# A change to a kernel

A Trainium2 kernel in raw Bass. Each change is traced through the code before it is run; then its result is given, and at the end why.

## The inputs

From the reference program:

~~~python
kernel_name = 'mk_decoder_postln_d1_seqx_r8_a974d6'
~~~

The reference program's inputs, by name, type and shape:

~~~text
x: float32 [4, 256, 256]
ctx_1024: float32 [4, 256, 128]
L0_attn_Wq: float32 [256, 256]
L0_attn_Wk: float32 [256, 256]
L0_attn_Wv: float32 [256, 256]
L0_attn_Wb: float32 [256, 16]
L0_attn_o_norm_weight: float32 [16]
L0_attn_Wo: float32 [256, 256]
L0_xattn_in_proj_w: float32 [256, 128]
L0_xattn_conv_w: float32 [256, 4]
L0_xattn_conv_b: float32 [256]
L0_xattn_x_proj_w: float32 [40, 256]
L0_xattn_dt_proj_w: float32 [256, 8]
L0_xattn_dt_proj_b: float32 [256]
L0_xattn_A_log: float32 [256, 16]
L0_xattn_D: float32 [256]
L0_ffn_shared_w1: float32 [2, 256, 176]
L0_ffn_shared_b1: float32 [2, 176]
L0_ffn_shared_w2: float32 [2, 176, 256]
L0_ffn_shared_b2: float32 [2, 256]
L0_ffn_routed_w1: float32 [16, 256, 176]
L0_ffn_routed_b1: float32 [16, 176]
L0_ffn_routed_w2: float32 [16, 176, 256]
L0_ffn_routed_b2: float32 [16, 256]
L0_ffn_centroids: float32 [16, 256]
L0_ffn_bias: float32 [16]
~~~

## The kernel

This version passes the check below. Parts that the changes do not touch are left out, as marked.

~~~python
from contextlib import ExitStack
import concourse.bass as bass
from concourse import mybir
F32 = mybir.dt.float32
BF16 = mybir.dt.bfloat16
F32R = mybir.dt.float32r
ALU = mybir.AluOpType
ACT = mybir.ActivationFunctionType
AX_X = mybir.AxisListType.X
P = 128
B, L, D = 4, 256, 256
T = B * L
KT = D // P
H, DH = 16, 16
HH = P // DH
C = 16
NC = L // C
W3 = 3 * C
CH = NC // 2
CLO = 2
BL = 2 * L
GB = 2
GT_ = GB * L
NG = B // GB
DM, DS, DC, DR = 128, 16, 4, 8
DI = 2 * DM
LP = L + DC - 1
NE, NSH, KR, DFF = 16, 2, 4, 176
NX = NE + NSH
FT = -(-NX * DFF // P)
FP = FT * P
EPS = 1e-5
LN2 = 0.6931471805599453
SCALE_LOG2 = 20
LN_EXP = "natural_log_exp_and_others"
HT = 2
TP = HT * DH
NT = P // TP
C_ID, C_BLK, C_E, C_MA, C_MP, C_BIAS = 0, 128, 256, 272, 288, 304
C_HM = C_BIAS + 6
C_HN = C_HM + HT
C_HE = C_HN + HT
BI_ONE, BI_EPS, BI_K, BI_Q, BI_TINY, BI_LESS = range(6)
C_ALL = C_HE + HT * C
TILE_K, TILE_KT, TILE_T, TILE_W = range(4)
TILE_U, TILE_S, TILE_G = TILE_K, TILE_KT, TILE_T
NREC = NC - 2
NITER = NG * DS
MID = 2
GATE_PARTS = 8
NT2 = NG * FT
HC = C // 2
PAD = C * C + C
NWS = 2
FREE = NSH * DFF // P
NHC = 4
RING = 8
HOP = 0.15
NBC = 3
BLOCK, FETCH = 256, 3.75
BEGIN = {1: ("act", "kn"), 2: ("act", "S1"), 3: ("act", "tile_t"), "dt": ("dve", "P3"), "scan": ("act", "kn")}
AHEAD = {("attention", 0): 30, ("attention", 1): 30, ("attention", 2): 50, ("attention", 3): 50, ("experts", 0): 160, ("experts", 1): -80, ("middle", 0): 50, ("middle", 1): 180, ("ssm", 0): 300, ("ssm", 1): -300, ("else", 0): 30}
SSM = ("decay0", "decay1", "dbu", "scan", "add", "padd", "sum", "bc")
MIDDLE = ("gate", "yT", "ynorm", "x3T", "split", *(f"gates{part}" for part in range(GATE_PARTS)))
EXPERTS = ("hid", "relu", "mul", "lo", "out", "wload")
OTHER = ("xe", "conv", "silu", "wb", "b", "beta_st", "dt_rows", "dtlo", "rows", "zero", "dt", "wraw", "whi", "wlo", "wst", "y_out", "sel",
         "b2", "fin", "nst", "nap", "outs")
def stage(name, i):
    if name in SSM:
        return "ssm", i // DS
    if name in MIDDLE:
        return "middle", i
    if name in EXPERTS:
        return "experts", i // FT
    return ("else", 0) if name in OTHER else ("attention", i)
class Plan:
    def __init__(self):
        self.ops, self.turns, self.ins = {}, {}, {}
        self.order = {e: [] for e in ("pe", "act", "dve", "pool", "sp")}
    def op(self, engine, name, which, us, after=(), takes=(), frees=(), lag=0.0, ins=0):
        key = (engine, name, which)
        self.ops[key] = (us, lag, [a for a in after if a], list(takes), list(frees))
        self.ins[key] = ins
        return key
    def play(self, fixed, begin):
        users, way = {k: [] for k in self.ops}, {}
        for k, (_, _, after, _, _) in self.ops.items():
# ... lines 88 to 105 left out
        done, open_ = {}, [k for k in self.ops if not left[k]]
        def choice(k):
            at = max([done[a] + HOP * (a[0] != k[0]) for a in self.ops[k][2]] + [engine[k[0]]])
            banks = []
            for key in self.ops[k][3]:
                name = key[0]
                if name in fixed:
                    b = fixed[name](key)
                    at = max(at, bank_at[b])
                else:
                    free = [b for b in sorted(ring) if b not in banks]
                    b = min(free, key=lambda b: bank_at[b])
                    at = max(at, bank_at[b])
                banks.append(b)
            return at, banks
        while open_:
            ways = {k: choice(k) for k in open_}
            k = min(open_, key=lambda k: (ways[k][0], -way[k] - AHEAD.get(stage(*k[1:]), 0)))
            at, banks = ways[k]
            us, lag, _, takes, frees = self.ops[k]
            open_.remove(k)
            self.order[k[0]].append(k[1:])
            now, left_ins = at + (us if not self.ins[k] else 0.0), self.ins[k]
            while left_ins:
                n = min(left_ins, BLOCK - in_block)
                now += us * n / self.ins[k]
                in_block += n
# ... lines 133 to 142 left out
            for key in frees:
                if key[0] == "bank":
                    ring.add(key[1])
                    bank_at[key[1]] = done[k]
                else:
                    bank_at[self.turns[key][0]] = done[k]
            for n in users[k]:
                left[n] -= 1
                if not left[n]:
                    open_.append(n)
        self.done = done
def attention(op, b, on, wo):
    if b in BEGIN:
        on = [*on, (*BEGIN[b], b - 1)]
    k = op("pe", "k", b, 1.9, on, takes=[("k", b)], ins=16)
    vt = op("dve", "vt", b, .8, [("act", "v", b), *([("pe", "UW1", b - 2)] if b >= 2 else [])])
    beta = op("sp", "beta", b, 2.0, [("sp", "beta_st", 0), *([("dve", "solve2", b - 2)] if b >= 2 else [])], lag=3.0)
    k = op("act", "k", b, .7, [k])
    ssk = op("pe", "ssk", b, 1.2, [k], takes=[("ssk", b)], ins=8)
    r = op("act", "kn", b, 1.5, [ssk, *wo], frees=[("ssk", b)])
    kn = op("dve", "kn", b, .8, [r], frees=[("k", b)])
    q = op("pe", "q", b, 1.9, [ssk], takes=[("q", b)], ins=16)
    q = op("act", "q", b, .7, [q, r])
    ssq = op("pe", "ssq", b, 1.2, [q], takes=[("ssq", b)], ins=8)
    qn = op("act", "qn", b, 1.5, [ssq, kn], frees=[("ssq", b)])
    qn = op("dve", "qn", b, .8, [qn], frees=[("q", b)])
    tile_k = op("act", "tile_k", b, 1.4, [kn])
    p, d, a = tile_k, qn, None
    for w in range(4):
        p = op("pe", f"P{w}", b, 1.5, [p, qn], takes=[(f"P{w}", b)], ins=128)
        d = op("dve", f"P{w}", b, .65, [p, d, beta])
        a = op("act", f"P{w}", b, .95, [d, a], frees=[(f"P{w}", b)])
    s = op("dve", "solve0", b, 7.5, [d])
    s = op("dve", "solve1", b, 6.4, [s])
    s = op("dve", "solve2", b, 1.9, [s, beta])
    tile_t = op("act", "tile_t", b, 1.4, [s])
    uw, w_, u_, gq, h_ = [], [], [], [], []
    for c in range(2):
        uw.append(op("pe", f"UW{c}", b, 1.9, [tile_t, a, vt, *uw], takes=[(f"UW{c}", b)], ins=256))
    for c in range(2):
        w_.append(op("dve", f"UW{c}", b, .9, [uw[c], *w_]))
        u_.append(op("act", f"UW{c}", b, .45, [w_[c], *u_], frees=[(f"UW{c}", b)]))
        p = op("pe", f"GQ{c}", b, 1.5, [w_[c], *gq], takes=[(f"GQ{c}", b)], ins=256)
        gq.append(op("dve", f"GQ{c}", b, 1.4, [p], frees=[(f"GQ{c}", b)]))
        h_.append(op("pe", f"H{c}", b, 1.4, [u_[c], *h_], takes=[(f"H{c}", b)], ins=256 if c == 0 else 224))
    tile_u = op("act", "tile_u", b, 1.4, [u_[1]])
    s = op("act", "H0", b, .25, [h_[0]])
    tile_s, base, o = [], [], []
    for c in range(1, NREC + 1):
        p = op("pe", f"S{c}", b, .4, [s, gq[c // CH], h_[c // CH]], ins=32)
        s = op("act", f"S{c}", b, .25, [p], frees=[(f"H{c // CH}", b)] * (c in (CH - 1, NREC)))
        if c in (CH - 1, NREC):
            tile_s.append(op("act", f"tile_s{c // CH}", b, .85, [s, h_[c // CH]]))
    for c in range(4):
        base.append(op("pe", f"base{c}", b, 1.05, [tile_u, *base], takes=[("O", b)] * (c == 0), ins=128))
    for c in range(2):
        o.append(op("pe", f"O{c}", b, 1.6, [base[3], tile_s[c], gq[1], *o], ins=224 + 32 * c))
    o = op("act", "O1", b, 1.25, [o[1]], frees=[("O", b)])
    ms = op("pe", "ms", b, 1.2, [o], takes=[("ms", b)])
    ms = op("act", "ms", b, 1.4, [ms], frees=[("ms", b)])
    on = op("dve", "on", b, .9, [ms])
    wo = op("pe", "wo", b, 2.0, [on], takes=[("wo", b)], ins=16)
    ln = op("dve", "ln", b, 2.1, [wo], frees=[("wo", b)])
    ln = op("act", "ln", b, .6, [ln])
    return on, wo, op("dve", "lnorm", b, 1.0, [ln])
def work():
    plan = Plan()
    op = plan.op
    xe, silu = [], []
# ... lines 212 to 214 left out
    for et in range(2):
# ... lines 216 to 224 left out
    p = op("pe", "b", 0, 3.6, [p], takes=[("b", 0), ("b", 1)], ins=16)
    beta = op("act", "b", 0, 3.8, [p, *v, silu[1]], frees=[("b", 0), ("b", 1)])
    op("sp", "beta_st", 0, .6, [beta], lag=2.6)
    dt = op("pe", "dt_rows", 0, 6.7, silu, takes=[("xdbl", 0), ("xdbl", 1)])
    dtlo = op("act", "dtlo", 0, 1.8, [dt, beta])
    rows = op("dve", "rows", 0, 1.4, [dtlo], frees=[("xdbl", 0), ("xdbl", 1)])
    kept = op("sp", "rows", 0, .3, [rows], lag=2.6)
    zero = op("dve", "zero", 0, .5, [rows])
    pe_, act_, dve_ = dtlo, dtlo, rows
    for et in range(2):
        pe_ = op("pe", "dt", et, 2.0, [pe_, (*BEGIN["dt"], 0)], takes=[("dt", et, 0), ("dt", et, 1)])
        act_ = op("act", "dt", et, 7.3, [pe_, dve_] if et else [pe_], frees=[("dt", et, 0), ("dt", et, 1)])
        dve_ = op("pool", "dt", et, 10.4, [act_, kept])
    staged = []
    for g in range(FT):
        r = op("sp", "wraw", g, .3, [staged[g - NWS][1] if g >= NWS else None, ("pool", "dbu", g)], lag=3.5)
        h = op("act", "whi", g, .62, [r])
        lo = op("pool", "wlo", g, 1.3, [h])
        staged.append((lo, op("sp", "wst", g, .3, [lo], lag=4.0)))
    on, wo, lnorm = {}, {}, {}
    for b in range(B):
        on[b], wo[b], lnorm[b] = attention(op, b, [on[b - 2]] if b >= 2 else [eye], [wo[b - 2]] if b >= 2 else [])
    add, scan, dbu, sums, y_out = {}, {}, {}, {}, []
    padd = {}
    for i in range(NITER):
        th, n = divmod(i, DS)
        bc = op("sp", "bc", i, .3, [kept, dbu.get(i - NBC), add.get(i - NBC), padd.get(i - NBC)], lag=3.2)
        decay = op("act", "decay0", i, .75, [dve_, zero, scan.get(i - 2)])
        decay = op("act", "decay1", i, .75, [decay])
        dbu[i] = op("pool", "dbu", i, 2.5, [bc, dve_, scan.get(i - 2)])
        scan[i] = op("dve", "scan", i, 2.4, [decay, dbu[i], (*BEGIN["scan"], 0) if i == 0 else None, sums.get(i - NHC)])
        add[i] = op("dve", "add", i, .7, [scan[i], bc])
        padd[i] = op("pool", "padd", i, 1.3, [scan[i], bc])
        sums[i] = op("pe", "sum", i, 2.05, [add[i], padd[i], sums.get(i - 1), *(y_out if n == 0 else [])],
                     takes=[("ysum", th, 0), ("ysum", th, 1)] * (n == 0), ins=8)
        if n == DS - 1:
            y_out = [op("dve", "y_out", th, 1.7, [sums[i], dve_],
                        frees=[("bank", 2), ("bank", 3)] if th == NG - 1 else [("ysum", th, 0), ("ysum", th, 1)])]
            y_done = y_out[0]
            if th == 0:
                y_first = y_done
    chain_end = [on[2], on[3]]
    sel = op("sp", "sel", 0, 1.0, chain_end, lag=4.0)
    outs, rel, lo_, hid, loads = {}, {}, {}, {}, {}
    normed, seq, out_seq = None, None, None
    mid_done = {}
    for th in range(NG):
        a = op("act", "gate", th, 3.9, [y_first if th == 0 else y_done, lnorm[2 * th], lnorm[2 * th + 1]])
        d = op("dve", "gate", th, 1.7, [a])
        p = op("pe", "yT", th, 2.0, [d], takes=[("yT", th, 0), ("yT", th, 1)])
        d = op("dve", "yT", th, 3.8, [p, normed], frees=[("yT", th, 0), ("yT", th, 1)])
        a = op("act", "yT", th, .6, [d])
        normed = d = op("dve", "ynorm", th, 2.0, [a])
        p = op("pe", "x3T", th, 2.0, [d], takes=[("x3T", th, 0), ("x3T", th, 1)])
        a3 = op("act", "x3T", th, 1.4, [p], frees=[("x3T", th, 0), ("x3T", th, 1)])
        a = op("act", "split", th, 1.1, [a3, *chain_end])
        split = op("dve", "split", th, 1.3, [a])
# ... lines 282 to 284 left out
        for part in range(1, 6):
# ... lines 286 to 300 left out
        fin = op("dve", "fin", th, 2.0, [p], frees=[("out", th, 0), ("out", th, 1)])
        mid_done[th + 10] = fin
    for th in range(NG):
# ... lines 304 to 310 left out
PLAN = work()
def decoder_layer(nc, x_tok_d, x_t_d, ctx_t_d, wqkvb_d, onorm_d, wo_d, inproj_d, convw_d, convb_d, xproj_d,
                  dtproj_d, dtb_d, alog_d, dskip_d, w12_d, b1_d, b2_d, cent_d, ebias_d, const_d,
                  sel_d, lmask_d, out_d):
    turns, order = PLAN.turns, PLAN.order
    v_order = [which for name, which in order["act"] if name == "v"]
    scr_w = nc.dram_tensor("scr_w", (FT, P, 2, 2 * D), F32).ap()
    scr_x = nc.dram_tensor("scr_x", (2 * DS, T), F32).ap()
    scr_b = nc.dram_tensor("scr_b", (B, HH, BL), F32).ap()
    with ExitStack() as ctx:
        def sb(name, shape, dt=F32):
            return ctx.enter_context(nc.sbuf_tensor(name, shape, dt))
        def sem(name):
            return ctx.enter_context(nc.semaphore(name))
        def sems(name, n=2):
            return [sem(f"{name}{i}") for i in range(n)]
        bank = [ctx.enter_context(nc.psum_tensor(f"bank{i}", [P, 512], F32)) for i in range(8)]
# ... lines 328 to 350 left out
        ln_r = [sb(f"ln_r{g}", [P, 4]) for g in range(3)]
        b1 = sb("b1", [P, FT])
        cent = sb("cent", [P, KT, NE])
        ebias = sb("ebias", [P, NE])
        sig = sb("sig", [P, 4, NE])
        sc = sb("sc", [P, 4, NE])
        rank = sb("rank", [P, 4, NE])
        gsum = sb("gsum", [P, 4])
        g96 = sb("g96", [P, 4, 96])
        lmask = sb("lmask", [P, NE * NE])
        arena_s = sb("arena_s", [P, 8 * GT_])
        arena_h = sb("arena_h", [P, 2 * NHC * GT_])
        bc = sb("bc", [P, NBC, 2, GT_])
        du = sb("du", [P, 2, T])
        delta = sb("delta", [P, 2, T])
        u = sb("u", [P, 2, T])
        layer = ctx.enter_context(ExitStack())
        def sb_of_layer(name, shape, dt=F32):
            return layer.enter_context(nc.sbuf_tensor(name, shape, dt))
        tiles = [[sb_of_layer(f"tiles{x}_{k}", [P, 2, 2, CH, HT, DH]) for k in range(4)] for x in range(2)]
# ... lines 371 to 380 left out
        sel = sb_of_layer("sel", [96, FP], BF16)
        b2 = sb_of_layer("b2", [NX, D])
        def w1_tile(i, part, kt):
            return w_ring[:, i % RING, part, P * kt:P * kt + P]
        def w2_tile(i, part):
            return w_ring[:, i % RING, part, D:2 * D]
        ident = const[:, C_ID:C_ID + P]
        blk = const[:, C_BLK:C_BLK + P]
        eye16 = const[:, C_E:C_E + C]
        mask_a = const[:, C_MA:C_MA + C]
        mask_p = const[:, C_MP:C_MP + C]
        head_mask = const[:, C_HM:C_HM + HT]
        head_minus = const[:, C_HN:C_HN + HT]
        head_eye = const[:, C_HE:C_HE + HT * C].rearrange("p (g n) -> p g n", g=HT)
        def bias_col(i):
            return const[:, C_BIAS + i:C_BIAS + i + 1]
        xpad = arena_s[:, 0:2 * B * LP].rearrange("p (e b l) -> p e b l", e=2, b=B)
        ctxT = arena_s[:, 2 * B * LP:2 * B * LP + T]
        dA = arena_s[:, 0:4 * GT_].rearrange("p (k n) -> p k n", k=2)
        dBu = arena_s[:, 4 * GT_:8 * GT_].rearrange("p (k n) -> p k n", k=2)
        sp_z = arena_h[:, 0:T]
        sp_w = arena_h[:, T:2 * T]
        sp_l = arena_h[:, 2 * T:3 * T]
        inproj = arena_h[:, 2 * T:2 * T + DI]
        xproj = arena_h[:, 2 * T + DI:2 * T + DI + 2 * 104].rearrange("p (e n) -> p e n", e=2)
        hst = [arena_h[:, 2 * GT_ * k:2 * GT_ * (k + 1)] for k in range(NHC)]
        rows, dtlo = du[0:2 * DS, 0, :], du[:, 1, :]
        def hcn(t):
            return t.rearrange("p (h c n) -> p h c n", h=2, c=NC)
        def hjn(t):
            return t.rearrange("p (h c n) -> p h c n", h=2, c=CH)
        def hcg(x):
            return tiles[x][TILE_K][:, :, :, :, :, :].rearrange("p a h c g n -> p (a h c) g n").rearrange("p (h c) g n -> p h c g n", h=2)
        def csn(t):
            return t.rearrange("p (c q) -> p c q", c=CLO)[:, :, 0:C * C].rearrange("p c (s n) -> p c s n", s=C)
        def flat(t):
            return t[:, :, :, :].rearrange("p h c n -> p (h c n)")
# ... lines 418 to 429 left out
        s_kept = sems("s_kept", NWS)
# ... lines 431 to 435 left out
        s_full = sems("s_full", 8)
# ... lines 437 to 450 left out
        s_dve = sem("s_dve")
        s_dA0 = sem("s_dA0")
        s_dA = sem("s_dA")
        s_scan = sem("s_scan")
        s_dbu = sem("s_dbu")
        s_hc = sem("s_hc")
        s_hcp = sem("s_hcp")
        s_summed = sem("s_summed")
# ... lines 459 to 505 left out
        LD_SSM, LD_C, LD_ATT, LD_SEL = 8 * 16, 3 * 16, 3 * 16, 2 * 16
        def part(name):
            return slice(CH * int(name[-1]), CH * int(name[-1]) + CH)
        @block.sync
        def _(sp):
            def load(dst, src, s):
                sp.dma_start(dst, src).then_inc(s, 16)
# ... lines 513 to 526 left out
            def read(key):
                b_, n = turns[key]
                sp.wait_ge(s_full[b_], n + 1)
            def keep_beta():
                sp.wait_ge(s_sig, NG)
                for th in range(NG):
                    for half in range(2):
                        sp.dma_start(scr_b[GB * th:GB * th + GB, :, L * half:L * half + L].rearrange("b h l -> h b l"),
                                     at_g[th][HH * half:HH * half + HH, :].rearrange("h (b l) -> h b l", b=GB)).then_inc(s_bst, 16)
            def spread_beta(b):
                x, n = b % 2, b // 2
                if b == 0:
                    sp.wait_ge(s_bst, 16 * 4)
                if n:
                    sp.wait_ge(s_at[x], 4 * n)
                    sp.wait_ge(s_turned[x], n)
                for h in range(HH):
                    sp.dma_start(beta_kc[x][DH * h:DH * h + DH, :], scr_b[b, h, :].partition_broadcast(DH)).then_inc(s_beta[x], 16)
                for q in range(HH // 2):
                    sp.dma_start(binst[x][32 * q:32 * q + 32, :].rearrange("p (g j) -> p g j", g=2),
                                 scr_b[b, 2 * q:2 * q + 2, :].rearrange("g (p j) -> p g j", j=C)).then_inc(s_binst[x], 16)
            def keep_rows():
                sp.wait_ge(s_rows, NG)
                sp.dma_start(scr_x, rows).then_inc(s_xkept, 16)
            def spread_rows(i):
                th, n = divmod(i, DS)
                if i == 0:
                    sp.wait_ge(s_xkept, 16)
                    sp.wait_ge(s_u, 2)
                if i >= NBC:
                    sp.wait_ge(s_dbu, i - NBC + 1)
                    sp.wait_ge(s_hc, i - NBC + 1)
                    sp.wait_ge(s_hcp, i - NBC + 1)
                sp.dma_start(bc[:, i % NBC, :, :],
                             scr_x.rearrange("(k n) t -> n k t", k=2)[n, :, GT_ * th:GT_ * th + GT_].partition_broadcast(P)).then_inc(s_bc[i % NBC], 16)
            def fetch_raw(g):
                if g >= NWS:
                    sp.wait_ge(s_kept[g % NWS], 16 * (g // NWS))
                sp.dma_start(w_hl[g % NWS][:, 1, :].bitcast(F32), w12_d[g]).then_inc(s_raw[g % NWS], 16)
            def keep(g):
                sp.wait_ge(s_wlo, g + 1)
                sp.dma_start(scr_w[g], w_hl[g % NWS][:, :, :].bitcast(F32)).then_inc(s_kept[g % NWS], 16)
            def fetch(i):
                if i == 0:
                    for s in range(NWS):
                        sp.wait_ge(s_kept[s], 16 * ((FT - 1 - s) // NWS + 1))
                if i < RING:
                    read(("O", B - 2))
                    read(("O", B - 1))
                    for x in range(2):
                        sp.wait_ge(s_on[x], 2)
                else:
                    sp.wait_ge(s_hguse, i - RING + 1)
                sp.dma_start(w_ring[:, i % RING, :, :].bitcast(F32), scr_w[i % FT]).then_inc(s_wld[i % RING], 16)
            def fetch_sel():
                for x in range(2):
                    sp.wait_ge(s_on[x], 2)
                load(sel[:, :], sel_d, s_ld_sel)
                load(b2[:, :], b2_d, s_ld_sel)
            def give_out(th):
                for n in range(4 * th, 4 * th + 4):
                    sp.wait_ge(s_last, n + 1)
                    sp.dma_start(out_d[P * n:P * (n + 1), :], xres[:, n, :]).then_inc(s_out, 16)
            for name, which in order["sp"]:
                if name == "beta_st":
                    keep_beta()
                elif name == "beta":
# ... lines 594 to 610 left out
        def _(pool):
# ... lines 612 to 618 left out
            def link(ins):
                chain[0] += 1
                ins.then_inc(s_pool, 1)
                pool.wait_ge(s_pool, chain[0])
            def softplus(et):
                pool.wait_ge(s_sp, et + 1)
                link(pool.tensor_tensor(sp_w, sp_w, sp_z, ALU.subtract))
                link(pool.tensor_tensor(sp_l, sp_l, sp_w, ALU.subtract))
                link(pool.tensor_tensor(delta[:, et, :], delta[:, et, :], sp_l, ALU.add))
                pool.nop().then_inc(s_spf, 1)
                pool.nop().then_inc(s_delta, 1)
                if et == 0:
                    pool.wait_ge(s_xkept, 16)
                pool.tensor_tensor(du[:, et, :], delta[:, et, :], u[:, et, :], ALU.mult).then_inc(s_du, 1)
            def split_lo(g):
                pool.wait_ge(s_whi, g + 1)
                w = w_hl[g % NWS]
                pool.tensor_tensor(w[:, 1, :], w[:, 1, :].bitcast(F32), w[:, 0, :], ALU.subtract).then_inc(s_wlo, 1)
            def inputs(i):
                th = i // DS
                if i == 0:
                    pool.wait_ge(s_du, 2)
                pool.wait_ge(s_bc[i % NBC], 16 * (i // NBC + 1))
                if i >= 2:
                    pool.wait_ge(s_scan, i - 1)
                pool.tensor_tensor(dBu[:, i % 2, :].rearrange("p (e t) -> p e t", e=2), du[:, :, GT_ * th:GT_ * th + GT_],
                                   bc[:, i % NBC, 0, :].unsqueeze(1).broadcast_to([P, 2, GT_]), ALU.mult).then_inc(s_dbu, 1)
            def add_states(i):
                pool.wait_ge(s_bc[i % NBC], 16 * (i // NBC + 1))
                pool.wait_ge(s_scan, i + 1)
                h = hst[i % NHC][:, GT_:2 * GT_]
                pool.tensor_tensor(h, h, bc[:, i % NBC, 1, :], ALU.mult).then_inc(s_hcp, 1)
            def hidden_lo(i):
                pool.wait_ge(s_hghi, i + 1)
                pool.tensor_tensor(hg_lo[i % 2][:, :], hrel[:, i % 2, :], hg_hi[i % 2][:, :], ALU.subtract).then_inc(s_hglo, 1)
# ... lines 654 to 665 left out
        def _(pe):
            def fill(key):
                b_, n = turns[key]
                if n:
                    pe.wait_ge(s_free[b_], n)
                return bank[b_]
            def filled(key, mm):
                mm.then_inc(s_full[turns[key][0]], 1)
            def conv_input(i):
                et, th = divmod(i, 2)
                pe.wait_ge(s_ld_ssm, LD_SSM)
                k = ("xe", i)
                filled(k, pe.matmul(fill(k)[:, :], inproj[:, P * et:P * et + P],
                                    ctxT[:, GT_ * th:GT_ * th + GT_], start=True, stop=True))
            def dt_rows():
                pe.wait_ge(s_u, 2)
                for th in range(NG):
                    k = ("xdbl", th)
                    o = fill(k)
                    for et in range(2):
                        mm = pe.matmul(o[0:104, :], xproj[:, et, :], u[:, et, GT_ * th:GT_ * th + GT_],
                                       start=(et == 0), stop=(et == 1))
                    filled(k, mm)
            def betas():
                pe.wait_ge(s_ld_c, LD_C)
                for th in range(NG):
                    k = ("b", th)
                    o = fill(k)
                    for kt in range(KT):
                        mm = pe.matmul(o[0:H, :], wqkvb[:, kt, 3 * D:3 * D + H], xT[:, kt, GT_ * th:GT_ * th + GT_],
                                       start=(kt == 0), stop=(kt == KT - 1))
                    filled(k, mm)
            def dt_all(et):
                pe.wait_ge(s_dtlo, NG)
                for th in range(NG):
                    k = ("dt", et, th)
                    filled(k, pe.matmul(fill(k)[:, :], dtproj[96:96 + DR, P * et:P * et + P],
                                        dtlo[96:96 + DR, GT_ * th:GT_ * th + GT_], start=True, stop=True))
            def sum_states(i):
                th, n = divmod(i, DS)
                pe.wait_ge(s_hc, i + 1)
                pe.wait_ge(s_hcp, i + 1)
                for et in range(2):
                    k = ("ysum", th, et)
                    o = fill(k) if n == 0 else bank[turns[k][0]]
                    mm = pe.matmul(o[:, :], ident, hst[i % NHC][:, GT_ * et:GT_ * et + GT_], start=(n == 0), stop=(n == DS - 1))
                    if n == DS - 1:
                        filled(k, mm)
                if n < DS - 1:
                    mm.then_inc(s_summed, 1)
            def products(o, at, x, k, half, c, moving, start, stop):
                for t in range(NT):
                    r = slice(TP * t, TP * t + TP)
                    w = hcg(x)[r, half, c, :, :] if k == TILE_K else tiles[x][k][r, c // CH, half, c % CH, :, :]
                    mm = pe.matmul(o[r, at], w.rearrange("p g n -> p (g n)"), moving[r],
                                   start=start, stop=stop, skip_group_check=True)
                return mm
# ... lines 723 to 836 left out
            def y_rows(th):
                for bb in range(GB):
                    k = ("yT", th, bb)
                    o = fill(k)
                    pe.wait_ge(s_ys, GB * th + bb + 1)
                    for lt in range(2):
                        for et in range(2):
                            at = GT_ * th + L * bb + P * lt
                            mm = pe.transpose(o[:, D * lt + P * et:D * lt + P * et + P], u[:, et, at:at + P], ident)
                    filled(k, mm)
            def x3_columns(th):
                for n in range(2):
                    k = ("x3T", th, n)
                    o = fill(k)
                    pe.wait_ge(s_x3, 4 * th + 2 * n + 2)
                    for kt in range(KT):
                        for lt in range(2):
                            at = L * kt + P * lt
                            mm = pe.transpose(o[:, at:at + P], xres[:, 4 * th + 2 * n + lt, P * kt:P * kt + P], ident)
                    filled(k, mm)
            def gates(th, part):
                if part == 0:
                    if th == 0:
# ... lines 860 to 894 left out
            def out_bank(th, tt):
                return bank[turns[("out", th, tt // 2)][0]][:, D * (tt % 2):D * (tt % 2) + D]
# ... lines 897 to 911 left out
            def output_bias(th):
                for tt in range(4):
                    mm = pe.matmul(out_bank(th, tt), gT[th][0:NX, P * tt:P * tt + P], b2[:, :], start=False, stop=True,
                                   skip_group_check=True)
                    if tt % 2:
                        filled(("out", th, tt // 2), mm)
# ... lines 918 to 943 left out
        def _(act):
            chain = [0]
            def link(ins):
                chain[0] += 1
                ins.then_inc(s_act, 1)
                act.wait_ge(s_act, chain[0])
            def take(key):
                b_, n = turns[key]
                act.wait_ge(s_full[b_], n + 1)
                return bank[b_]
            def free(key):
                act.nop().then_inc(s_free[turns[key][0]], 1)
            def signal(ins, s, count, key):
                ins.then_inc(s, 1)
                act.wait_ge(s, count)
                free(key)
            def conv_rows(i):
                et, th = divmod(i, 2)
                k = ("xe", i)
                o = take(k)
                link(act.activation(xpad[:, et, GB * th:GB * th + GB, DC - 1:LP],
                                    o[:, :].rearrange("p (b l) -> p b l", b=GB), ACT.Copy))
                free(k)
                act.nop().then_inc(s_xpad, 1)
            def betas():
                for th in range(NG):
                    k = ("b", th)
                    signal(act.activation(at_g[th][0:H, :], take(k)[0:H, :], ACT.Sigmoid), s_sig, th + 1, k)
                nc.scalar.preload_act_table_set(LN_EXP)
            def silu(et):
                act.wait_ge(s_conv, et + 1)
                act.activation(u[:, et, :], u[:, et, :], ACT.Silu).then_inc(s_u, 1)
            def dt_rows():
                link(act.activation(negA[:, :, :], alog[:, :, :], ACT.Exp))
                link(act.activation(negA[:, :, :], negA[:, :, :], ACT.Copy, scale=-1.0))
                for th in range(NG):
                    o = take(("xdbl", th))
                    act.activation(dtlo[96:96 + DR, GT_ * th:GT_ * th + GT_], o[96:96 + DR, :], ACT.Copy).then_inc(s_dtlo, 1)
            def softplus(et):
                if et:
# ... lines 984 to 995 left out
            def decays(i, et):
                th, n = divmod(i, DS)
                if i >= 2:
                    act.wait_ge(s_scan, i - 1)
                else:
                    act.wait_ge(s_delta, 2)
                    act.wait_ge(s_dA0, 2)
                o = dA[:, i % 2, GT_ * et:GT_ * et + GT_].rearrange("p (b l) -> p b l", b=GB)[:, :, 1:L]
                src = delta[:, et, GT_ * th:GT_ * th + GT_].rearrange("p (b l) -> p b l", b=GB)[:, :, 1:L]
                act.activation(o, src, ACT.Exp, scale=negA[:, et, n:n + 1]).then_inc(s_dA, 1)
            def spread(x, kind, src, done):
                for g in range(HT):
                    act.activation(tiles[x][kind][:, :, :, :, g, :], hcn(src[:, :]).rearrange("p h (a c) n -> p a h c n", a=2), ACT.Copy,
                                   scale=head_mask[:, g:g + 1]).then_inc(done[x], 1)
# ... lines 1010 to 1031 left out
                if name == "tile_k":
# ... lines 1033 to 1047 left out
                if name == "tile_t":
# ... lines 1049 to 1055 left out
                if name == "tile_u":
# ... lines 1057 to 1092 left out
            def rstd(g):
                norms[g] += 1
                act.wait_ge(s_var[g], norms[g])
                link(act.activation(ln_r[g][:, :], ln_mv[g][:, :, 1], ACT.Ln, bias=bias_col(BI_EPS)))
                act.activation(ln_r[g][:, :], ln_r[g][:, :], ACT.Exp, scale=-0.5).then_inc(s_rstd[g], 1)
            def gate(th):
                act.wait_ge(s_yout, 2 * (th + 1))
                for bb in range(GB):
                    b = GB * th + bb
                    act.wait_ge(s_x2[b], 2)
                    act.activation(delta[:, :, L * b:L * b + L], xres[:, 2 * b:2 * b + 2, :], ACT.Silu).then_inc(s_z, 1)
                nc.scalar.preload_act_table_set(LN_EXP)
            def x3_columns(th):
                for n in range(2):
                    k = ("x3T", th, n)
                    o = take(k)[:, :].rearrange("p (k t) -> p k t", k=KT)
                    at = GT_ * th + L * n
                    signal(act.activation(xT[:, :, at:at + L], o, ACT.Copy),
                           s_x3T, 2 * th + n + 1, k)
            def split_x3(th):
                act.activation(x_hl[th][:, 0, :, :], xT[:, :, GT_ * th:GT_ * th + GT_], ACT.Copy).then_inc(s_xhi, 1)
            def gates(th, part):
                if part == 0:
                    if th == 0:
                        act.wait_ge(s_ld_small, 80)
                    k = ("score", th)
                    o = take(k)
                    signal(act.activation(sig[:, :, :], o[:, 0:4 * NE].rearrange("p (t e) -> p t e", t=4), ACT.Sigmoid),
                           s_sige, th + 1, k)
                    nc.scalar.preload_act_table_set(LN_EXP)
                if part == GATE_PARTS - 2:
                    act.activation(gT[th], take(("gT", th))[0:32, :], ACT.Copy).then_inc(s_gT, 1)
            def split_hi(g):
                act.wait_ge(s_raw[g % NWS], 16 * (g // NWS + 1))
                w = w_hl[g % NWS]
                act.activation(w[:, 0, :], w[:, 1, :].bitcast(F32), ACT.Copy).then_inc(s_whi, 1)
            def hidden_relu(i):
                k = ("h", i)
                o = take(k)
                if i >= 2:
                    act.wait_ge(s_hglo, i - 1)
                signal(act.activation(hrel[:, i % 2, :], o[:, :], ACT.Relu, bias=b1[:, i % FT:i % FT + 1]),
                       s_rel, i + 1, k)
# ... lines 1136 to 1165 left out
        def _(dve):
            chain = [0]
            def link(ins):
                chain[0] += 1
                ins.then_inc(s_dve, 1)
                dve.wait_ge(s_dve, chain[0])
            def take(key):
                b_, n = turns[key]
                dve.wait_ge(s_full[b_], n + 1)
                return bank[b_]
            def free(key):
                dve.nop().then_inc(s_free[turns[key][0]], 1)
            def signal(ins, s, count, key):
                ins.then_inc(s, 1)
                dve.wait_ge(s, count)
                free(key)
# ... lines 1182 to 1196 left out
            def norm_apply(g, first, tiles, done):
                dve.wait_ge(s_rstd[g], norms[g])
                for tt in range(tiles):
                    dve.tensor_scalar(xres[:, first + tt, :], xres[:, first + tt, :], ln_mv[g][:, tt, 0:1],
                                      ln_r[g][:, tt:tt + 1], ALU.subtract, ALU.mult).then_inc(done, 1)
            def conv(et):
                dve.wait_ge(s_ld_ssm, LD_SSM)
                dve.wait_ge(s_pad, 1)
                dve.wait_ge(s_xpad, 2 * et + 2)
                v = u[:, et, :].rearrange("p (b l) -> p b l", b=B)
                link(dve.tensor_scalar(v, xpad[:, et, :, 0:L], convw[:, et, 0:1], convb[:, et:et + 1], ALU.mult, ALU.add))
                for k in range(1, DC):
                    ins = dve.scalar_tensor_tensor(out=v, in0=xpad[:, et, :, k:k + L], scalar=convw[:, et, k:k + 1],
                                                   in1=v, op0=ALU.mult, op1=ALU.add)
                    if k < DC - 1:
                        link(ins)
                ins.then_inc(s_conv, 1)
            def constants():
                dve.wait_ge(s_ld_c, LD_C)
                for x in range(2):
                    dve.tensor_copy(qke[x][:, :, :, 2 * C:W3].rearrange("p h c n -> p (h c) n"),
                                    eye16.unsqueeze(1).broadcast_to([P, 2 * NC, C])).then_inc(s_eye, 1)
            def row_copies():
                for th in range(NG):
                    k = ("xdbl", th)
                    o = take(k)
                    dve.wait_ge(s_dtlo, th + 1)
                    signal(dve.tensor_copy(rows[:, GT_ * th:GT_ * th + GT_], o[0:2 * DS, :]), s_rows, th + 1, k)
            def begin():
                for k in range(2):
                    v = dA[:, k, :].rearrange("p (n l) -> p n l", l=L)[:, :, 0:1]
                    dve.memset(v, 0.0).then_inc(s_dA0, 1)
                dve.wait_ge(s_dA0, 2)
            def scan(i):
                dve.wait_ge(s_dA, 2 * (i + 1))
                dve.wait_ge(s_dbu, i + 1)
                if i >= NHC:
                    th, n = divmod(i - NHC, DS)
                    if n < DS - 1:
                        dve.wait_ge(s_summed, i - NHC + 1 - th)
                    else:
                        for et in range(2):
                            take(("ysum", th, et))
                link(dve.tensor_tensor_scan(hst[i % NHC], dA[:, i % 2, :], dBu[:, i % 2, :], 0.0, ALU.mult, ALU.add))
                dve.nop().then_inc(s_scan, 1)
            def add_states(i):
                dve.wait_ge(s_bc[i % NBC], 16 * (i // NBC + 1))
                h = hst[i % NHC][:, 0:GT_]
                link(dve.tensor_tensor(h, h, bc[:, i % NBC, 1, :], ALU.mult))
                dve.nop().then_inc(s_hc, 1)
            def y_out(th):
                if th == 0:
                    dve.wait_ge(s_ld_small, 80)
                c_ = slice(GT_ * th, GT_ * th + GT_)
                for et in range(2):
                    k = ("ysum", th, et)
                    o = take(k)
                    signal(dve.scalar_tensor_tensor(out=u[:, et, c_], in0=u[:, et, c_], scalar=dskip[:, et:et + 1],
                                                    in1=o[:, :], op0=ALU.mult, op1=ALU.add), s_yout, 2 * th + et + 1, k)
            def solve(b, stage):
                x, n = b % 2, b // 2
                a_c, t_c = csn(a_own[x][:, :]), csn(tt_s[x][:, :])
                two = [tmp_o[x][:, :].rearrange("p (s t r) -> p s t r", s=HC, t=HC), sq[x][:, :].rearrange("p (s t r) -> p s t r", s=HC, t=HC)]
                def block(t, i, j):
                    return t[:, :, HC * i:HC * i + HC, HC * j:HC * j + HC]
# ... lines 1262 to 1276 left out
                if stage == 1:
                    y = block(a_c, 1, 0)
                    for left, right, to, sign in ((block(a_c, 0, 1), block(t_c, 1, 1), y, False),
                                                  (block(t_c, 0, 0), y, block(t_c, 0, 1), True)):
                        for c in range(CLO):
                            dve.tensor_tensor(two[c], left[:, c, :, :].unsqueeze(2).broadcast_to([P, HC, HC, HC]),
                                              right[:, c, :, :].rearrange("p r t -> p t r").unsqueeze(1).broadcast_to([P, HC, HC, HC]),
                                              ALU.mult).then_inc(s_dve, 1)
                        for c in range(CLO):
                            chain[0] += 1
# ... lines 1287 to 1298 left out
            def step(name, b):
# ... lines 1300 to 1317 left out
                if name[0] == "P":
# ... lines 1319 to 1321 left out
                    dve.tensor_tensor(vkp[x][:, half, cs, 2 * C:W3], o[:, :, 0:C],
                                      mask_p.unsqueeze(1).broadcast_to([P, CH, C]), ALU.mult).then_inc(s_dve, 1)
                    chain[0] += 1
                    dve.wait_ge(s_beta[x], 16 * HH * (n + 1))
                    dve.tensor_tensor(hcn(at_g[x][:, :])[:, half, cs, :], o[:, :, C:2 * C],
                                      hcn(beta_kc[x][:, :])[:, half, cs, :], ALU.mult).then_inc(s_at[x], 1)
                if name[:5] == "solve":
                    solve(b, int(name[5]))
                if name[:2] == "UW":
                    o = take(k)[:, :].rearrange("p (m n) -> p m n", m=NC)[:, :, C:2 * C]
                    dve.tensor_tensor(tiles[x][TILE_W][:, int(name[2]), :, :, :, :].rearrange("p h c g n -> p (h c) g n"),
                                      o.unsqueeze(2).broadcast_to([P, NC, HT, C]),
                                      head_mask.unsqueeze(1).unsqueeze(3).broadcast_to([P, NC, HT, C]), ALU.mult).then_inc(s_tile_w[x], 1)
                if name[:2] == "GQ":
                    o = hjn(take(k)[:, :])
                    for g in range(HT):
                        dve.scalar_tensor_tensor(out=tiles[x][TILE_G][:, int(name[2]), :, :, g, :].rearrange("p h c n -> p (h c) n"),
                                                 in0=o[:, :, :, 0:C].rearrange("p h c n -> p (h c) n"), scalar=head_minus[:, g:g + 1],
                                                 in1=head_eye[:, g:g + 1, :].broadcast_to([P, NC, C]),
                                                 op0=ALU.mult, op1=ALU.add).then_inc(s_gq[x], 1)
                    q = qke[x][:, :, part(name), 0:C]
                    signal(dve.tensor_tensor(q, q, o[:, :, :, C:2 * C], ALU.subtract),
                           s_gq[x], (HT + 1) * (2 * n + int(name[2]) + 1), k)
                if name == "on":
# ... lines 1346 to 1351 left out
                    dve.scalar_tensor_tensor(out=v, in0=v, scalar=onorm[:, 0:1], in1=k_uv[x][:, :],
                                             op0=ALU.mult, op1=ALU.mult).then_inc(s_on[x], 1)
                if name == "ln":
                    k = ("wo", b)
# ... lines 1356 to 1359 left out
                if name == "lnorm":
                    norm_apply(x, 2 * b, 2, s_x2[b])
            def gate(th):
                dve.wait_ge(s_yout, 2 * (th + 1))
                for bb in range(GB):
                    b = GB * th + bb
                    dve.wait_ge(s_x2[b], 2)
                    dve.wait_ge(s_z, b + 1)
                    yv = u[:, :, L * b:L * b + L]
                    dve.tensor_tensor(yv, yv, delta[:, :, L * b:L * b + L], ALU.mult).then_inc(s_ys, 1)
            def y_rows(th):
                for n in range(2):
                    k = ("yT", th, n)
                    x = xres[:, 4 * th + 2 * n:4 * th + 2 * n + 2, :]
                    link(dve.tensor_tensor(x, x, take(k)[:, :].rearrange("p (t d) -> p t d", t=2), ALU.add))
                    free(k)
                norm_stats(MID, 4 * th, 4)
            def split_x3(th):
                dve.wait_ge(s_xhi, th + 1)
                dve.tensor_tensor(x_hl[th][:, 1, :, :], xT[:, :, GT_ * th:GT_ * th + GT_], x_hl[th][:, 0, :, :],
                                  ALU.subtract).then_inc(s_xlo, 1)
            def gates(th, part):
                rk0, rk1 = rk
                ge = rk0.rearrange("p (t e j) -> p t e j", t=4, e=NE)
# ... lines 1384 to 1429 left out
            def hidden_gated(i):
                dve.wait_ge(s_rel, i + 1)
                h = hrel[:, i % 2, :]
                if i % FT >= FREE:
                    k = ("G", i)
                    link(dve.tensor_tensor(h, h, take(k)[:, :], ALU.mult))
                    free(k)
                if i >= 2:
                    dve.wait_ge(s_hguse, i - 1)
                dve.tensor_copy(hg_hi[i % 2][:, :], h).then_inc(s_hghi, 1)
            def add_experts(th):
                for tt in range(4):
                    k = ("out", th, tt // 2)
                    o = take(k)[:, D * (tt % 2):D * (tt % 2) + D]
                    link(dve.scalar_tensor_tensor(out=xres[:, 4 * th + tt, :], in0=xres[:, 4 * th + tt, :], scalar=2.0,
                                                  in1=o, op0=ALU.mult, op1=ALU.add))
                    if tt % 2:
                        free(k)
# ... lines 1448 to 1482 left out
_OUTS = [((4, 256, 256), "float32")]
def kernel(**inputs):
# ... lines 1485 to 1493 left out
    def side_by_side(shared, routed):
        return np.concatenate([shared, routed], axis=0)
# ... lines 1496 to 1505 left out
    b2 = side_by_side(v["L0_ffn_shared_b2"], v["L0_ffn_routed_b2"])
# ... lines 1507 to 1525 left out
    lmask = np.tile((np.arange(NE)[None, :] < np.arange(NE)[:, None]).reshape(1, -1), (P, 1)).astype(np.float32)
    sel = (np.arange(96)[:, None] % 32 == np.arange(FP)[None, :] // DFF).astype(ml_dtypes.bfloat16)
    arrays = {
# ... lines 1529 to 1532 left out
        "onorm": np.tile(v["L0_attn_o_norm_weight"], HH).reshape(P, 1),
# ... lines 1534 to 1553 left out
    args = [nc.dram_tensor(k, a.shape, mybir.dt.from_np(a.dtype), kind="ExternalInput").ap() for k, a in arrays.items()]
    out = nc.dram_tensor("out_0", (T, D), F32, kind="ExternalOutput").ap()
# ... lines 1556 to 1559 left out
~~~

## The check

Each version is built for the chip and then run in the instruction-level simulator with its race detector on. The run must end, and the outputs must be finite and agree with the reference within bounds. A version can fail by a data race, a semaphore race, a deadlock, NaN or inf, wrong values, a read of memory that it has not written, or a refusal by the build. The simulator fills memory that was never written with NaN and refuses most reads of bytes that still belong to an earlier tile.

## Change 1, to the kernel above

~~~diff
--- before.py
+++ after.py
@@ -53,26 +53,11 @@
 PAD = C * C + C
 NWS = 2
 FREE = NSH * DFF // P
-NHC = 4
+NHC = 5
 RING = 8
 HOP = 0.15
-NBC = 3
+NBC = 4
 BLOCK, FETCH = 256, 3.75
-BEGIN = {1: ("act", "kn"), 2: ("act", "S1"), 3: ("act", "tile_t"), "dt": ("dve", "P3"), "scan": ("act", "kn")}
-AHEAD = {("attention", 0): 30, ("attention", 1): 30, ("attention", 2): 50, ("attention", 3): 50, ("experts", 0): 160, ("experts", 1): -80, ("middle", 0): 50, ("middle", 1): 180, ("ssm", 0): 300, ("ssm", 1): -300, ("else", 0): 30}
-SSM = ("decay0", "decay1", "dbu", "scan", "add", "padd", "sum", "bc")
-MIDDLE = ("gate", "yT", "ynorm", "x3T", "split", *(f"gates{part}" for part in range(GATE_PARTS)))
-EXPERTS = ("hid", "relu", "mul", "lo", "out", "wload")
-OTHER = ("xe", "conv", "silu", "wb", "b", "beta_st", "dt_rows", "dtlo", "rows", "zero", "dt", "wraw", "whi", "wlo", "wst", "y_out", "sel",
-         "b2", "fin", "nst", "nap", "outs")
-def stage(name, i):
-    if name in SSM:
-        return "ssm", i // DS
-    if name in MIDDLE:
-        return "middle", i
-    if name in EXPERTS:
-        return "experts", i // FT
-    return ("else", 0) if name in OTHER else ("attention", i)
 class Plan:
     def __init__(self):
         self.ops, self.turns, self.ins = {}, {}, {}
@@ -120,7 +105,7 @@
             return at, banks
         while open_:
             ways = {k: choice(k) for k in open_}
-            k = min(open_, key=lambda k: (ways[k][0], -way[k] - AHEAD.get(stage(*k[1:]), 0)))
+            k = min(open_, key=lambda k: (ways[k][0], -way[k]))
             at, banks = ways[k]
             us, lag, _, takes, frees = self.ops[k]
             open_.remove(k)
@@ -152,8 +137,8 @@
                     open_.append(n)
         self.done = done
 def attention(op, b, on, wo):
-    if b in BEGIN:
-        on = [*on, (*BEGIN[b], b - 1)]
+    if b % 2:
+        on = [*on, ("act", "tile_u", b - 1)]
     k = op("pe", "k", b, 1.9, on, takes=[("k", b)], ins=16)
     vt = op("dve", "vt", b, .8, [("act", "v", b), *([("pe", "UW1", b - 2)] if b >= 2 else [])])
     beta = op("sp", "beta", b, 2.0, [("sp", "beta_st", 0), *([("dve", "solve2", b - 2)] if b >= 2 else [])], lag=3.0)
@@ -232,7 +217,7 @@
     zero = op("dve", "zero", 0, .5, [rows])
     pe_, act_, dve_ = dtlo, dtlo, rows
     for et in range(2):
-        pe_ = op("pe", "dt", et, 2.0, [pe_, (*BEGIN["dt"], 0)], takes=[("dt", et, 0), ("dt", et, 1)])
+        pe_ = op("pe", "dt", et, 2.0, [pe_, ("act", "tile_k", 0)], takes=[("dt", et, 0), ("dt", et, 1)])
         act_ = op("act", "dt", et, 7.3, [pe_, dve_] if et else [pe_], frees=[("dt", et, 0), ("dt", et, 1)])
         dve_ = op("pool", "dt", et, 10.4, [act_, kept])
     staged = []
@@ -248,11 +233,11 @@
     padd = {}
     for i in range(NITER):
         th, n = divmod(i, DS)
-        bc = op("sp", "bc", i, .3, [kept, dbu.get(i - NBC), add.get(i - NBC), padd.get(i - NBC)], lag=3.2)
+        bc = op("sp", "bc", i, .3, [kept, dbu.get(i - NBC), add.get(i - NBC), padd.get(i - NBC)], lag=4.5)
         decay = op("act", "decay0", i, .75, [dve_, zero, scan.get(i - 2)])
         decay = op("act", "decay1", i, .75, [decay])
-        dbu[i] = op("pool", "dbu", i, 2.5, [bc, dve_, scan.get(i - 2)])
-        scan[i] = op("dve", "scan", i, 2.4, [decay, dbu[i], (*BEGIN["scan"], 0) if i == 0 else None, sums.get(i - NHC)])
+        dbu[i] = op("pool", "dbu", i, 2.5, [bc, dve_, sums.get(i - NHC)])
+        scan[i] = op("dve", "scan", i, 2.4, [decay, dbu[i]])
         add[i] = op("dve", "add", i, .7, [scan[i], bc])
         padd[i] = op("pool", "padd", i, 1.3, [scan[i], bc])
         sums[i] = op("pe", "sum", i, 2.05, [add[i], padd[i], sums.get(i - 1), *(y_out if n == 0 else [])],
@@ -358,7 +343,7 @@
         gsum = sb("gsum", [P, 4])
         g96 = sb("g96", [P, 4, 96])
         lmask = sb("lmask", [P, NE * NE])
-        arena_s = sb("arena_s", [P, 8 * GT_])
+        arena_s = sb("arena_s", [P, 2 * B * LP])
         arena_h = sb("arena_h", [P, 2 * NHC * GT_])
         bc = sb("bc", [P, NBC, 2, GT_])
         du = sb("du", [P, 2, T])
@@ -395,9 +380,8 @@
         def bias_col(i):
             return const[:, C_BIAS + i:C_BIAS + i + 1]
         xpad = arena_s[:, 0:2 * B * LP].rearrange("p (e b l) -> p e b l", e=2, b=B)
-        ctxT = arena_s[:, 2 * B * LP:2 * B * LP + T]
+        ctxT = bc[:, NBC - 1, :, :].rearrange("p k n -> p (k n)")
         dA = arena_s[:, 0:4 * GT_].rearrange("p (k n) -> p k n", k=2)
-        dBu = arena_s[:, 4 * GT_:8 * GT_].rearrange("p (k n) -> p k n", k=2)
         sp_z = arena_h[:, 0:T]
         sp_w = arena_h[:, T:2 * T]
         sp_l = arena_h[:, 2 * T:3 * T]
@@ -639,9 +623,15 @@
                 if i == 0:
                     pool.wait_ge(s_du, 2)
                 pool.wait_ge(s_bc[i % NBC], 16 * (i // NBC + 1))
-                if i >= 2:
-                    pool.wait_ge(s_scan, i - 1)
-                pool.tensor_tensor(dBu[:, i % 2, :].rearrange("p (e t) -> p e t", e=2), du[:, :, GT_ * th:GT_ * th + GT_],
+                if i >= NHC:
+                    last, n = divmod(i - NHC, DS)
+                    if n < DS - 1:
+                        pool.wait_ge(s_summed, i - NHC + 1 - last)
+                    else:
+                        for et in range(2):
+                            b_, turn = turns[("ysum", last, et)]
+                            pool.wait_ge(s_full[b_], turn + 1)
+                pool.tensor_tensor(hst[i % NHC].rearrange("p (e t) -> p e t", e=2), du[:, :, GT_ * th:GT_ * th + GT_],
                                    bc[:, i % NBC, 0, :].unsqueeze(1).broadcast_to([P, 2, GT_]), ALU.mult).then_inc(s_dbu, 1)
             def add_states(i):
                 pool.wait_ge(s_bc[i % NBC], 16 * (i // NBC + 1))
@@ -1230,14 +1220,7 @@
             def scan(i):
                 dve.wait_ge(s_dA, 2 * (i + 1))
                 dve.wait_ge(s_dbu, i + 1)
-                if i >= NHC:
-                    th, n = divmod(i - NHC, DS)
-                    if n < DS - 1:
-                        dve.wait_ge(s_summed, i - NHC + 1 - th)
-                    else:
-                        for et in range(2):
-                            take(("ysum", th, et))
-                link(dve.tensor_tensor_scan(hst[i % NHC], dA[:, i % 2, :], dBu[:, i % 2, :], 0.0, ALU.mult, ALU.add))
+                link(dve.tensor_tensor_scan(hst[i % NHC], dA[:, i % 2, :], hst[i % NHC], 0.0, ALU.mult, ALU.add))
                 dve.nop().then_inc(s_scan, 1)
             def add_states(i):
                 dve.wait_ge(s_bc[i % NBC], 16 * (i // NBC + 1))
~~~

### Trace

1. Hunks in order.
 - NHC 4→5 and NBC 3→4: ring depth of `hst` (in `arena_h`) and of `bc` with `s_bc`.
 - BEGIN, AHEAD and `stage` go; the choice key in `play` loses its AHEAD term.
 - `attention`: an odd b now starts after ("act","tile_u",b-1).
 - `dt` op: depends on ("act","tile_k",0).
 - Loop of `work`: bc lag 4.5; `dbu` depends on `sums.get(i - NHC)` instead of `scan.get(i - 2)`; `scan` keeps only decay and dbu.
 - `arena_s` shrinks from 8·GT_ to 2·B·LP floats.
 - `ctxT` moves into bc slot NBC-1; `dBu` is dropped.
 - Pool `inputs` writes `hst[i % NHC]` and takes over the `s_summed`/`s_full` wait.
 - DVE `scan` runs in place on `hst` and loses that wait.

2. Sizes. LP = 256+3 = 259, so `arena_s` is 2·4·259 = 2072 floats. `xpad` uses all 2072; `dA` uses 4·512 = 2048. Both fit. `ctxT` needs T = 1024 floats, and bc slot 3 holds 2·512 = 1024 contiguous floats. `arena_h` is 2·5·512 = 5120 floats; `sp_l` ends at 3072 and xproj at 2048+256+208 = 2512. Per partition, arena_s drops 2024 floats (8096 bytes), arena_h gains 4096 bytes and bc gains 4096 bytes: net +96 bytes. The total cannot be formed because many allocations are left out; growth is tiny.

3. Name check. `dBu` was used in `inputs` and `scan`, both changed. `turns` is bound at the top of `decoder_layer`, so Pool sees it. `bc` is allocated before `ctxT` is formed. Whether `rk` or another unseen alias reaches past float 2072 of `arena_s` is in left-out lines; no claim is made. The `s_bc` allocation is also left out.

4. Can the new bc traffic overwrite `ctxT` while the PE still reads it? Slot 3 is first written by `spread_rows(3)`, which has no NBC wait since 3 < 4. At i == 0 the same SP stream ran `sp.wait_ge(s_xkept, 16)` and `sp.wait_ge(s_u, 2)`. `s_u` = 2 needs both Silus, each after `s_conv`, which needs `s_xpad` 2 and then 4, incremented after ACT read the "xe" banks, filled by the four matmuls that read `ctxT`. The plan creates bc(i) without a printed link to bc(i-1), but all early bc ops become ready on `kept` together. Could bc(3) be ordered before bc(0) on SP? Then its own wait would be missing. The choice key breaks equal times by `-way[k]`; `way` is the longest remaining path in spirit, and bc(0) heads the longest chain. Even reversed, `kept` follows `keep_rows`, whose SP wait is `s_rows >= 2`; that needs "xdbl" filled, and `dt_rows` on PE waits `s_u` 2. `keep_rows` precedes any bc in SP order through the `kept` dependency, so the read is ordered either way.

5. Who could still use `hst[0..2]` bytes when Pool's `dbu` first writes them? These alias `sp_z`, `sp_w`, `sp_l`, inproj and xproj. `inputs(0)` waits `s_du >= 2`; Pool's softplus for et = 1 has waited `s_sp` 2 and linked each subtract and the add, so its own accesses are finished. inproj and xproj were consumed by PE before `s_dtlo`, hence before `dt`. ACT's part is left out; its printed handover is `s_sp`. Formerly DVE's scan wrote these bytes, also ordered behind ACT's decays; now Pool depends on `s_sp` covering ACT's last touch. Pool itself reads and rewrites `sp_w` and `sp_z` right after that wait, so the handover has to cover those two regions; `sp_l` is written by Pool on the same handover.

6. Slot recycling. i = 0..4 use slots 0..4 with no wait. i = 5: divmod(0,16) = (0,0), wait `s_summed >= 1`; sum(0) gives that first increment. i = 19: j = 14, wait 15. i = 20: j = 15, n = 15, no `s_summed` increment exists for it, and the code waits `s_full` of both ysum banks at turn+1, which the last matmuls of group 0 raise. i = 21: j = 16, last = 1, wait 16+1-1 = 16: fifteen from group 0 plus sum(16). i = 31: j = 26, wait 26, which is 15 + 11. All counts match.

7. Does that single wait cover every user of slot j? sum(j) waited `s_hc >= j+1` (scan and DVE half done) and `s_hcp >= j+1` (Pool half done). The increment is on the et = 1 matmul, and the Trainium skill's TensorE page states that matmuls start and complete in program order, so the et = 0 read is finished too. Pool's full-slot write is therefore after scan(j), both adds and both reads.

8. Removed waits. `inputs` lost `s_scan >= i-1`; it protected `dBu[i % 2]`, which no longer exists. `scan` lost its `s_summed`/ysum wait; it still waits `s_dbu >= i+1`, and dbu(i) itself follows sum(i-5), so the order is inherited. `dA` double buffering is still held by ACT's `s_scan` wait. The in-place scan names the same contiguous range for in1 and out, element for element, and `link` waits its completion before `s_scan` rises.

9. The bc ring at depth four: i = 4 waits `s_dbu`, `s_hc`, `s_hcp` >= 1, and the readers wait `s_bc[0] >= 32`. i = 31 waits 28, on slot 3, readers at 16·8 = 128. Each slot has its own semaphore and one DMA outstanding, because refill needs the readers, who needed the fill.

10. Operands: Pool writes SBUF `hst` as [P,2,512] from du [P,2,512] and a broadcast bc; no PSUM operand, only a semaphore wait on a bank's count. Legal.

11. Could the new plan order deadlock? Printed code waits against plan edges: bc(i) on dbu, add, padd of i-4; dbu(i) on bc(i), du, sum(i-5); scan on decay and dbu; sum on both adds. Every wait has an edge, so per-engine orders taken from `play` are consistent. ("act","tile_u",b-1) and ("act","tile_k",0) are real keys, and forward references resolve in `play`, as the old ("dve","P3",0) reference did. Even b now starts from on[b-2] alone; parity buffers are guarded by that edge and by code such as `s_at[x]` and `s_turned[x]`. ysum keeps its fixed banks; the other bank bookkeeping is partly left out.

12. Weighing. No printed line shows an unordered access, a miscount or a cycle. The riskiest new access is Pool's `dbu` write into `hst[i % NHC]`, closed by `pool.wait_ge(s_summed, i - NHC + 1 - last)` and the ysum `s_full` wait; next is `ctxT` inside bc slot 3, closed by `s_u`. Remaining risk sits in unseen aliases of `arena_s`, the 96 bytes, and the reordered schedule. The forecast is a pass.

Verdict before the run: it passes the check (chance of passing: 77 in 100).

### Result

The version failed with a data race.

~~~text
RaceCondition: Single-core race (core 0)
READ(arena_s) without proper synchronization with prior op WRITE(arena_s) which is Activation instruction #144, but this READ is only synchronized with Activation instructions through #143.
Prior Instruction I-6425 : ACT Activation wait:S[s_scan]>=8 out=[dt.float32@arena_s_set+1537:[[2072, 128], [256, 2], [1, 255]]] in=[dt.float32@delta_set+1025:[[2048, 128], [256, 2], [1, 255]], 0, dt.float32@negA_set+25:[[32, 128], [1, 1]], 0] func=ActivationFunctionType.Exp  update:S[s_dA]++1
Current Instruction I-7470 : DVE TensorScalarPtr wait:S[s_dbu]>=10 out=[dt.float32@arena_h_set+4096:[[5120, 128], [1, 1024]]] in=[dt.float32@arena_s_set+1024:[[2072, 128], [1, 1024]], 0, dt.float32@arena_h_set+4096:[[5120, 128], [1, 1024]]] op0=AluOpType.mult reverse0=False op1=AluOpType.add reverse1=False apply_transpose=False is_tensor_scalar_addr=False is_scalar_tensor_tensor=True is_tensor_tensor_scan=True negate_second_output=False  update:S[s_dve]++1
~~~

## Trying a fix

The message pairs `decays(9, 1)` with `scan(9)`. ACT #144 waits `s_scan` >= 8, so i - 1 = 8, and writes from 1537 = 1024 + 512 + 1; the DVE read starts at 1024 and waits `s_dbu` >= 10. `scan(9)` also waits `s_dA` >= 20, the right count only if the decays of 0 to 9 come first. Cover stops at #143, so a decay of a later i, likely `decays(10, 0)`, supplied the twentieth increment before `decays(9, 1)`. `work` gives the decays no edge between consecutive i, and the change's new ordering key and edges rearranged the plan. A repair must make plan order match the counts. `s_scan`, `s_dbu`, `s_hc`, `s_hcp`, `s_whi` and `s_wlo` share this slip, so their operations get the same edges.

~~~diff
--- before.py
+++ after.py
@@ -224,5 +224,5 @@
     for g in range(FT):
         r = op("sp", "wraw", g, .3, [staged[g - NWS][1] if g >= NWS else None, ("pool", "dbu", g)], lag=3.5)
-        h = op("act", "whi", g, .62, [r])
+        h = op("act", "whi", g, .62, [r, staged[-1][0] if staged else None])
         lo = op("pool", "wlo", g, 1.3, [h])
         staged.append((lo, op("sp", "wst", g, .3, [lo], lag=4.0)))
@@ -235,10 +235,10 @@
         th, n = divmod(i, DS)
         bc = op("sp", "bc", i, .3, [kept, dbu.get(i - NBC), add.get(i - NBC), padd.get(i - NBC)], lag=4.5)
-        decay = op("act", "decay0", i, .75, [dve_, zero, scan.get(i - 2)])
+        decay = op("act", "decay0", i, .75, [dve_, zero, scan.get(i - 2), decay if i else None])
         decay = op("act", "decay1", i, .75, [decay])
-        dbu[i] = op("pool", "dbu", i, 2.5, [bc, dve_, sums.get(i - NHC)])
-        scan[i] = op("dve", "scan", i, 2.4, [decay, dbu[i]])
-        add[i] = op("dve", "add", i, .7, [scan[i], bc])
-        padd[i] = op("pool", "padd", i, 1.3, [scan[i], bc])
+        dbu[i] = op("pool", "dbu", i, 2.5, [bc, dve_, sums.get(i - NHC), dbu.get(i - 1)])
+        scan[i] = op("dve", "scan", i, 2.4, [decay, dbu[i], scan.get(i - 1)])
+        add[i] = op("dve", "add", i, .7, [scan[i], bc, add.get(i - 1)])
+        padd[i] = op("pool", "padd", i, 1.3, [scan[i], bc, padd.get(i - 1)])
         sums[i] = op("pe", "sum", i, 2.05, [add[i], padd[i], sums.get(i - 1), *(y_out if n == 0 else [])],
                      takes=[("ysum", th, 0), ("ysum", th, 1)] * (n == 0), ins=8)
~~~

With consecutive decays chained, the twentieth `s_dA` increment must be `decays(9, 1)`, and the other counts now name the operation their waits mean. Every new edge runs forward in i or g, so no cycle arises, and no memory is added. The edges alter the whole plan, including its bank turns, so a second misordering in attention or the left-out stages could appear. That, and the schedule untested until now, are the main risk; a pass remains more likely than not. Chance of passing: 66 in 100.

The patched version failed with a data race.

~~~text
RaceCondition: Single-core race (core 0)
WRITE(sel) without proper synchronization with prior op READ(w_hl0) that updates s_kept0 to 208, but this WRITE only waited on s_kept0 >= 192. Both are SDMA packets (numbered per (queue, engine) ring, over the whole run, in the order their producers registered them): prior is packets on HWDGE queue of SP (qSPDynamicHW) engines 0,1,2,3,4,5,6,7,8,9,10,11,12,13,14,15 (#145 on engine 0); current is packets on HWDGE queue of SP (qSPDynamicHW) engines 0,1,2,3,4,5,6,7,8,9,10,11,12,13,14,15 (#147 on engine 0): the two DMAs spray these bytes over their engines differently (or the simulator does not kno [cut]
[cut]
~~~

### A second try, on top of the first

The first race is gone from the report; its cause stands. Another now shows, hidden before or brought out by the added edges. `s_kept0` at 208 = 16 * 13 belongs to `keep(24)`, the last read of `w_hl0`; 192 = 16 * 12 is the wait in `fetch_raw(24)`. The write to `sel` is packet #147, the read #145; the message ends cut. The two tensors likely share bytes through a left-out allocation. `fetch_sel` waits only `s_on`, and issue order on one queue orders nothing across engines. `fetch(0)` has the needed final waits, but only helps when ordered first. `fetch_sel` therefore needs the same counts, for both slots since `b2` loads there too, and the `sel` operation needs edges from the last two `wst`, lest the SP wait before issuing them.

~~~diff
--- before.py
+++ after.py
@@ -250,5 +250,5 @@
                 y_first = y_done
     chain_end = [on[2], on[3]]
-    sel = op("sp", "sel", 0, 1.0, chain_end, lag=4.0)
+    sel = op("sp", "sel", 0, 1.0, [*chain_end, staged[-2][1], staged[-1][1]], lag=4.0)
     outs, rel, lo_, hid, loads = {}, {}, {}, {}, {}
     normed, seq, out_seq = None, None, None
@@ -564,4 +564,6 @@
                 sp.dma_start(w_ring[:, i % RING, :, :].bitcast(F32), scr_w[i % FT]).then_inc(s_wld[i % RING], 16)
             def fetch_sel():
+                for s in range(NWS):
+                    sp.wait_ge(s_kept[s], 16 * ((FT - 1 - s) // NWS + 1))
                 for x in range(2):
                     sp.wait_ge(s_on[x], 2)
~~~

FT is 25, so the waits ask for 208 on slot 0 and 192 on slot 1, the totals of 13 and 12 keeps. Both stores have then landed before `sel` or `b2` is written. The edges place every `wst` ahead of `sel`, so the SP cannot block itself, and they close no printed cycle. No memory is added. The plan moves again, and overlays in left-out lines could hide a further race, so the forecast stays only moderately favourable. Chance of passing: 68 in 100.

The patched version passed the check.

The passing run bears out ordering the decays and waiting for the last keeps before `sel` is loaded; it was not run on a chip. That `sel` shares bytes with `w_hl0` is reported by the message, which pairs a write of one with a read of the other; the allocation that makes them overlap is left out. That `b2` lies in the same bytes, the reason given for waiting on slot 1 too, is not shown. The patch cures both faults. No run tested the `dbu`, `scan`, `add`, `padd` and `whi` edges alone, and tying `whi` to the previous `wlo` orders more of the plan than the counts need. `bc` could be mended too: of the `bc` operations, only `spread_rows(0)` waits for `s_xkept`.

## Why change 1 failed

The rule comes from the code and the messages: a wait for a running count proves the operations it means only if no increment outside that count can stand in for one of theirs. A later increment is harmless when it is ordered after the wait or after the counted increments; `decays(10, 0)` was ordered after neither. The passing kernel lacked the decay edge too; only its schedule (AHEAD, BEGIN, other edges and lags) kept the order.

A chip could be harmed: the Trainium skill's PSUM page says that ScalarE's queue is strict FIFO, so with decay0(10) ahead of decay1(9) the count can be met before the write, and the scan can read older decays.

The second fault has its own rule. Within one ring, a later packet's write comes after an earlier packet's read, but nothing is ordered across engines. Two DMAs on one queue that spread shared bytes differently therefore need a completion wait. The passing kernel's `fetch_sel` had no such wait either; no printed line shows what gave the order there, likely a `fetch(0)` placed earlier by its schedule.

The trace in hindsight. Step 8 said "`dA` double buffering is still held by ACT's `s_scan` wait." That guards only overwriting, and only if the scans come in index order, which no edge of the failing version forces; whether `s_dA` proves the write was not asked. Step 11 then said "Every wait has an edge", treating "scan on decay and dbu" as enough. An edge to decay1(i) places scan(i) in the plan, but the emitted wait is a total, which needs all decays in order.

The schedule could not be fully replayed, but the missing guarantee was visible. So step 12's "No printed line shows an unordered access, a miscount or a cycle" was false. Step 4 noticed just this kind of gap for `bc` and did not carry it to `s_dA`. Steps 7 to 9 read the totals `s_hc`, `s_hcp` and `s_dbu` as proof of one index, but the failing version's edges do not chain successive add, padd or dbu operations either; none of these was reported as a fault.

The second fault was harder to see, since the allocation behind it is left out. Printed lines did show `fetch(0)` waiting for the last keeps and `fetch_sel` not, and step 12 named unseen aliases of `arena_s` only.

Step 5 is also wrong that Pool rewrites `sp_z`: it only reads it, and rewrites `sp_w` and `sp_l`.

To carry over. When a change alters the priorities or edges of a planner that emits engine order, check for each cumulative wait such as `s_dA >= 2 * (i + 1)` that the plan itself puts every later increment behind the counted ones, or behind the wait, not merely that the waiter has an edge to its own producer. Check also that each DMA into reused bytes is ordered after their last reader by a wait or an explicit drain that covers that reader, or, where that reader is a DMA, by one ring that carries each shared byte's read and then its write, rather than relying on where the old schedule placed it.
